# A change to a kernel

A Trainium2 kernel in raw Bass. Each change is traced through the code before it is run; then its result is given, and at the end why.

## The inputs

The reference program's inputs, by name, type and shape:

~~~text
x: float32 [16, 256, 512]
ctx_2048: float32 [16, 256, 512]
L0_attn_Wq: float32 [512, 512]
L0_attn_bq: float32 [512]
L0_attn_Wk: float32 [512, 512]
L0_attn_bk: float32 [512]
L0_attn_Wv: float32 [512, 512]
L0_attn_bv: float32 [512]
L0_attn_Wo: float32 [512, 512]
L0_attn_bo: float32 [512]
L0_attn_slopes: float32 [16]
L0_xattn_ssm_kernel: float32 [32, 512]
L0_xattn_D: float32 [32]
L0_ffn_router_gate: float32 [8, 512]
L0_ffn_expert_gate_up: float32 [8, 512, 512]
L0_ffn_expert_down: float32 [8, 256, 512]
~~~

## The kernel

This version passes the check below. Parts that the changes do not touch are left out, as marked.

~~~python
from contextlib import ExitStack
import concourse.bass as bass
from concourse import mybir
F32 = mybir.dt.float32
BF16 = mybir.dt.bfloat16
I32 = mybir.dt.int32
U32 = mybir.dt.uint32
ALU = mybir.AluOpType
ACT = mybir.ActivationFunctionType
AX_X = mybir.AxisListType.X
P = 128
EPS = 1e-5
ds = bass.ds
RSQRT_MAGIC = 1597463007.0
NEWTON_STEPS = 3
RSTD_OPS = 1 + 4 * NEWTON_STEPS
def wait_apart(engine, semaphore, value, passed):
    engine.wait_ge(semaphore, value)
    engine.sem_inc(passed, 1)
def reciprocal_sqrt(pool, out, variance, var_eps, scratch, step, count, done, passed):
    pool.tensor_scalar(var_eps, variance, EPS, None, ALU.add).then_inc(step, 1)
    wait_apart(pool, step, count + 1, passed)
# ... lines 23 to 32 left out
        last = pool.tensor_tensor(out, out, scratch, ALU.mult)
# ... lines 34 to 37 left out
def build_decoder(nc, x, ctx_t, wq_t, bq, wk_t, bk, wv_t, bv, wo_t, bo, slopes,
                  ssm_kernel, ssm_d, router_t, gate_up, down, out):
    B, T, E = x.shape
    H = slopes.shape[0]
    DH = E // H
    TT = T // P
    EC = E // P
    NT = B * TT
    HPC = P // DH
    Q_SCALE = DH ** -0.5
    SH = ssm_kernel.shape[0]
    SD = T // SH
    NE = router_t.shape[1]
    FI = down.shape[1]
    assert TT == 2 and EC == 4 and HPC == 4 and H == 16 and SD == 8 and B % 2 == 0
    x_tiles = x.rearrange("b (t p) e -> p (b t) e", p=P)
    out_tiles = out.rearrange("b (t p) e -> p (b t) e", p=P)
    with ExitStack() as whole:
        def sem(name):
            return whole.enter_context(nc.semaphore(name))
        def sbuf(name, shape, dt=F32, scope=whole):
            return scope.enter_context(nc.sbuf_tensor(name, shape, dt))
        def psum(name, shape, scope):
            return scope.enter_context(nc.psum_tensor(name, shape, F32))
        passed = sem("passed")
        x_res = sbuf("x_res", [P, NT, E])
# ... lines 64 to 70 left out
        kernel_pad = nc.dram_tensor("kernel_pad", [SH, P + E], F32)
        N_TOK = B * T
        TOP = 2
        N_TILES = TOP * N_TOK // P + NE
        META = 8
        ID, SCORE, EXPERT = 0, 1, 3
        ROW = E + META
        NO_TOKEN = 1.0e6
        sorted_rows = nc.dram_tensor("sorted_rows", [N_TILES * P, ROW], F32)
        expert_out = nc.dram_tensor("expert_out", [TOP * N_TOK, E], F32)
        with ExitStack() as scope:
            def sb(name, shape, dt=F32):
                return sbuf(name, shape, dt, scope)
            stats = sb("stats", [P, TT, 6])
            moments = sb("moments", [P, TT, 2])
            rstd = sb("rstd", [P, TT])
            wq = sb("wq", [P, EC, E])
            wk = sb("wk", [P, EC, E])
            wv = sb("wv", [P, EC, E])
            wo = sb("wo", [P, EC, E])
            bq_col = sb("bq_col", [P, EC])
            bk_col = sb("bk_col", [P, EC])
            bv_row = sb("bv_row", [P, E])
            bo_row = sb("bo_row", [P, E])
            slope_row = sb("slope_row", [P, H])
            dist_i = sb("dist_i", [P, T + P], I32)
            dist = sb("dist", [P, T + P])
            dist_neg = sb("dist_neg", [P, T + P])
            alibi = sb("alibi", [P, H, T + P])
            kernel_row = sb("kernel_row", [SH, P + E])
            free_row = sb("free_row", [P, ROW])
            d_col = sb("d_col", [SH, 1])
            xn_t = sb("xn_t", [P, EC, T])
            q_t = [sb(f"q_t{i}", [P, EC, T]) for i in range(2)]
            k_t = [sb(f"k_t{i}", [P, EC, T]) for i in range(2)]
            v = [sb(f"v{i}", [P, TT, E]) for i in range(2)]
            neg_scores = [sb(f"neg_scores{i}", [P, TT, T]) for i in range(2)]
            probs = [sb(f"probs{i}", [P, TT, T]) for i in range(2)]
# ... lines 109 to 116 left out
            ps_o = psum("ps_o", [P, TT, E], scope)
            ps_proj = psum("ps_proj", [P, 2, E], scope)
            x_load = [sem(f"x_load{i}") for i in range(2)]
            wqkv_load = sem("wqkv_load")
            wo_load = sem("wo_load")
            small_load = sem("small_load")
            kernel_store = sem("kernel_store")
# ... lines 124 to 126 left out
            alibi_step = sem("alibi_step")
            alibi_ready = sem("alibi_ready")
# ... lines 129 to 137 left out
            q_done = sem("q_done")
            q_kept = sem("q_kept")
            k_done = sem("k_done")
            k_kept = sem("k_kept")
# ... lines 142 to 148 left out
            scores_ready = sem("scores_ready")
            max_ready = sem("max_ready")
# ... lines 151 to 156 left out
            def after(k, par):
                return (k, 1) if par == 0 else (k + 1, 0)
            def before(k, par):
                return (k, 0) if par == 1 else (k - 1, 1)
            def batch(k, par):
                return k * 2 + par
            def head(k, par, h):
                return k * (2 * H) + (par * H + h)
            def is_first(k, par, h=0):
                return isinstance(k, int) and k == 0 and par == 0 and h < 2
            def steps(eng, emit):
                emit(0, 0, False, True)
                with eng.Fori(0, B // 2 - 1) as k:
                    emit(k, 1, True, True)
                    emit(k + 1, 0, True, True)
                emit(B // 2 - 1, 1, True, False)
            block = scope.enter_context(nc.Block())
            @block.sync
            def _(sp):
                def load_x(k, par):
                    b = batch(k, par)
                    sp.dma_start(x_res[:, ds(b * TT, TT), :], x_tiles[:, ds(b * TT, TT), :]).then_inc(x_load[par], 16)
                load_x(0, 0)
                for w, src in ((wq, wq_t), (wk, wk_t), (wv, wv_t)):
                    sp.dma_start(w[:], src.rearrange("(c p) f -> p c f", p=P)).then_inc(wqkv_load, 16)
                load_x(0, 1)
                sp.dma_start(wo[:], wo_t.rearrange("(c p) f -> p c f", p=P)).then_inc(wo_load, 16)
                with sp.Fori(1, B // 2) as k:
                    for par in range(2):
                        sp.wait_ge(x_load[par], k * 16)
                        load_x(k, par)
                sp.wait_ge(free_row_step, 2)
                sp.dma_start(sorted_rows.rearrange("(k p) c -> p k c", p=P),
                             free_row[:].unsqueeze(1).to_broadcast([P, N_TILES, ROW])).then_inc(free_rows_store, 16)
                sp.wait_ge(kernel_ready, 3)
                sp.dma_start(kernel_pad[:, :], kernel_row[:]).then_inc(kernel_store, 16)
                sp.wait_ge(kernel_store, 16)
                sp.wait_ge(free_rows_store, 16)
            @block.gpsimd
            def _(pool):
# ... lines 197 to 211 left out
                def rstd_of(k, par):
                    wait_apart(pool, moments_ready, batch(k, par) * TT + TT, passed)
                    reciprocal_sqrt(pool, rstd[:], moments[:, :, 1], var_eps[:, 0:TT], newton[:, 0:TT], rstd_step,
                                    batch(k, par) * RSTD_OPS, rstd_ready, passed)
                def add_output_bias(k, par):
                    b = batch(k, par)
                    pool.wait_ge(small_load, 16 * 7)
                    wait_apart(pool, xn_ready, b * TT + TT, passed)
                    for tt in range(TT):
                        tile = x_res[:, ds(b * TT + tt, 1), :].rearrange("p o e -> p (o e)")
                        pool.tensor_tensor(tile, tile, bo_row[:], ALU.add).then_inc(bias_added, 1)
                rstd_of(0, 0)
                add_output_bias(0, 0)
                def step(k, par, has_before, has_after):
                    if has_after:
                        rstd_of(*after(k, par))
                        add_output_bias(*after(k, par))
                steps(pool, step)
            @block.tensor
            def _(pe):
                def x_transposes(k, par, bank_read, read):
                    b = batch(k, par)
                    pe.wait_ge(xn_ready, b * TT + TT)
                    for half in range(2):
                        if bank_read is not None:
                            pe.wait_ge(bank_read, read + half)
                        for c in range(2):
                            for tt in range(TT):
                                e = 2 * half + c
                                last = pe.transpose(ps_proj[:, half, c * T + tt * P:c * T + tt * P + P],
                                                    xn[:, tt, e * P:e * P + P], ident[:])
                        last.then_inc(xt_done, 1)
                def q_or_k(k, par, half, w, done):
                    b = batch(k, par)
                    if w is wq:
                        pe.wait_ge(xt_kept, b * 2 + 2)
                    else:
                        pe.wait_ge(q_kept, b * EC + (2 * half + 2))
                    for c in range(2):
                        f = 2 * half + c
                        for e in range(EC):
                            last = pe.matmul(ps_proj[:, half, c * T:c * T + T], w[:, e, f * P:f * P + P],
                                             xn_t[:, e, :], start=(e == 0), stop=(e == EC - 1))
                    last.then_inc(done, 1)
                def v_rows(k, par, tt):
                    pe.wait_ge(k_kept, batch(k, par) * EC + (2 * tt + 2))
                    for e in range(EC):
                        last = pe.matmul(ps_proj[:, tt, :], xn_t[:, e, tt * P:tt * P + P], wv[:, e, :],
                                         start=(e == 0), stop=(e == EC - 1))
                    last.then_inc(v_done, 1)
# ... lines 262 to 272 left out
                def output_rows(k, par, tt):
                    pe.wait_ge(ot_kept, batch(k, par) * 2 + 2)
                    for e in range(EC):
                        last = pe.matmul(ps_proj[:, tt, :], o_t[:, e, tt * P:tt * P + P], wo[:, e, :],
                                         start=(e == 0), stop=(e == EC - 1))
                    last.then_inc(wo_done, 1)
                def scores(k, par, h):
                    b = batch(k, par)
                    if h == 0:
                        pe.wait_ge(q_kept, b * EC + EC)
                        pe.wait_ge(k_kept, b * EC + EC)
                    if not is_first(k, par, h):
                        pe.wait_ge(max_ready, head(k, par, h) - 1)
                    r, c = h % HPC, h // HPC
                    for tt in range(TT):
                        last = pe.matmul(ps_scores[h % 2][:, tt, :], q_t[par][DH * r:DH * r + DH, c, tt * P:tt * P + P],
                                         k_t[par][DH * r:DH * r + DH, c, :], start=True, stop=True)
                    last.then_inc(scores_ready, 1)
                def probs_transposes(k, par, h):
                    pe.wait_ge(probs_ready, head(k, par, h) + 1)
                    if not is_first(k, par, h):
                        pe.wait_ge(probs_t_kept[h % 2], batch(k, par) * (H // 2) + h // 2)
                    for jt in range(TT):
                        for tt in range(TT):
                            last = pe.transpose(ps_probs_t[h % 2][:, jt, tt * P:tt * P + P],
                                                probs[h % 2][:, tt, jt * P:jt * P + P], ident[:])
                    last.then_inc(probs_t_ready, 1)
                def pv(k, par, h):
                    b = batch(k, par)
                    if h == 0:
                        pe.wait_ge(v_kept, b * TT + TT)
                        if not is_first(k, par):
                            pe.wait_ge(o_kept, b * TT)
                    pe.wait_ge(probs_t_kept[h % 2], b * (H // 2) + (h // 2 + 1))
                    for tt in range(TT):
                        for jt in range(TT):
                            last = pe.matmul(ps_o[:, tt, h * DH:h * DH + DH], probs_t[h % 2][:, jt, tt * P:tt * P + P],
                                             v[par][:, jt, h * DH:h * DH + DH], start=(jt == 0), stop=(jt == TT - 1))
                    last.then_inc(pv_ready, 1)
                def step(k, par, has_before, has_after):
                    b, prev, nxt = batch(k, par), before(k, par), after(k, par)
                    for h in range(H):
                        if h + 2 < H:
                            scores(k, par, h + 2)
                        elif has_after:
                            scores(*nxt, h + 2 - H)
                        if has_before and h == 2:
                            o_transposes(*prev, b * TT + 1)
                        if has_before and h in (4, 5):
                            output_rows(*prev, h - 4)
                        if has_after and h == 6:
                            if has_before:
                                x_transposes(*nxt, x1_ready, b * TT - TT + 1)
                            else:
                                x_transposes(*nxt, v_kept, 1)
                        if has_after and h in (8, 9):
                            q_or_k(*nxt, h - 8, wq, q_done)
                        if has_after and h in (10, 11):
                            q_or_k(*nxt, h - 10, wk, k_done)
                        if has_after and h in (12, 13):
                            v_rows(*nxt, h - 12)
                        probs_transposes(k, par, h)
                        if h:
                            pv(k, par, h - 1)
                        elif has_before:
                            pv(*prev, H - 1)
# ... lines 339 to 356 left out
            def _(dve):
                def tile_of(k, par, tt):
                    return x_res[:, ds(batch(k, par) * TT + tt, 1), :].rearrange("p o e -> p (o e)")
                def token_stats(k, par):
                    dve.wait_ge(x_load[par], k * 16 + 16)
                    for tt in range(TT):
                        dve.bn_stats(stats[:, tt, :], tile_of(k, par, tt)).then_inc(stats_ready, 1)
                def token_moments(k, par):
                    wait_apart(dve, stats_ready, batch(k, par) * TT + TT, passed)
                    for tt in range(TT):
                        dve.bn_aggr(moments[:, tt, :], stats[:, tt, :]).then_inc(moments_ready, 1)
                def normalise(k, par, tt):
                    dve.wait_ge(rstd_ready, batch(k, par) + 1)
                    dve.tensor_scalar(xn[:, tt, :], tile_of(k, par, tt), moments[:, tt, 0:1], rstd[:, tt:tt + 1],
                                      ALU.subtract, ALU.mult).then_inc(xn_ready, 1)
                def keep_q(k, par, half):
                    dve.wait_ge(q_done, batch(k, par) * 2 + (half + 1))
                    for c in range(2):
                        f = 2 * half + c
                        dve.tensor_scalar(q_t[par][:, f, :], ps_proj[:, half, c * T:c * T + T], bq_col[:, f:f + 1],
                                          Q_SCALE, ALU.add, ALU.mult).then_inc(q_kept, 1)
                def keep_v(k, par, tt):
                    dve.wait_ge(v_done, batch(k, par) * TT + (tt + 1))
                    dve.tensor_tensor(v[par][:, tt, :], ps_proj[:, tt, :], bv_row[:], ALU.add).then_inc(v_kept, 1)
                def score_max(k, par, h):
                    g = head(k, par, h)
                    if not is_first(k, par, h):
                        dve.wait_ge(probs_ready, g - 1)
                    wait_apart(dve, scores_ready, g + 1, passed)
                    for tt in range(TT):
                        last = dve.tensor_tensor_reduce(neg_scores[h % 2][:, tt, :], ps_scores[h % 2][:, tt, :],
                                                        alibi[:, h, P - P * tt:P - P * tt + T], -1.0, 3e38,
                                                        ALU.add, ALU.min, neg_max[par][:, h, tt:tt + 1])
                    last.then_inc(max_ready, 1)
                def keep_probs_t(k, par, h):
                    g = head(k, par, h)
                    dve.wait_ge(probs_t_ready, g + 1)
                    if not is_first(k, par, h):
                        dve.wait_ge(pv_ready, g - 1)
                    dve.tensor_copy(probs_t[h % 2][:], ps_probs_t[h % 2][:]).then_inc(probs_t_kept[h % 2], 1)
# ... lines 397 to 406 left out
                def add_attention(k, par, tt):
                    b = batch(k, par)
                    dve.wait_ge(wo_done, b * TT + (tt + 1))
                    dve.wait_ge(bias_added, b * TT + TT)
                    dve.tensor_tensor(tile_of(k, par, tt), ps_proj[:, tt, :], tile_of(k, par, tt),
                                      ALU.add).then_inc(x1_ready, 1)
# ... lines 413 to 418 left out
                def step(k, par, has_before, has_after):
                    prev, nxt = before(k, par), after(k, par)
                    for h in range(H):
                        if h == 0 and has_before:
                            keep_probs_t(*prev, H - 1)
                        if h and (h - 1) % 2:
                            keep_probs_t(k, par, h - 1)
                        if h + 1 < H:
                            score_max(k, par, h + 1)
                        elif has_after:
                            score_max(*nxt, 0)
                        if has_before and h == 0:
                            keep_o(*prev)
                        if has_before and h in (5, 6):
                            add_attention(*prev, h - 5)
                        if has_before and h == 8:
                            x1_statistics(*prev)
                        if has_after:
                            if h == 1:
                                token_stats(*nxt)
                            if h == 2:
                                token_moments(*nxt)
                            if h in (3, 4):
                                normalise(*nxt, h - 3)
                            if h in (9, 10):
                                keep_q(*nxt, h - 9)
                            if h in (13, 14):
                                keep_v(*nxt, h - 13)
                token_stats(0, 0)
                token_moments(0, 0)
                for tt in range(TT):
# ... lines 450 to 453 left out
                dve.wait_ge(alibi_step, 1)
                dve.tensor_scalar(dist_neg[:], dist[:], -1.0, None, ALU.mult).then_inc(alibi_step, 1)
                dve.wait_ge(alibi_step, 2)
                dve.tensor_tensor(dist_neg[:], dist_neg[:], dist[:], ALU.min).then_inc(alibi_step, 1)
                dve.wait_ge(alibi_step, 3)
                for h in range(H):
                    dve.tensor_scalar(alibi[:, h, :], dist_neg[:], slope_row[:, h:h + 1], None,
                                      ALU.mult).then_inc(alibi_ready, 1)
                dve.tensor_tensor(kernel_row[:, P:P + 1], kernel_row[:, P:P + 1], d_col[:],
                                  ALU.add).then_inc(kernel_ready, 2)
                for half in range(2):
                    keep_q(0, 0, half)
                for tt in range(TT):
                    keep_v(0, 0, tt)
                dve.wait_ge(alibi_ready, H)
                score_max(0, 0, 0)
                steps(dve, step)
                last = (B // 2 - 1, 1)
# ... lines 472 to 477 left out
            def _(act):
                def keep_xt(k, par):
                    for half in range(2):
                        act.wait_ge(xt_done, batch(k, par) * 2 + (half + 1))
                        act.activation(xn_t[:, 2 * half:2 * half + 2, :], ps_proj[:, half, :], ACT.Copy)\
                            .then_inc(xt_kept, 1)
                def keep_k(k, par, half):
                    act.wait_ge(k_done, batch(k, par) * 2 + (half + 1))
                    for c in range(2):
                        f = 2 * half + c
                        act.activation(k_t[par][:, f, :], ps_proj[:, half, c * T:c * T + T], ACT.Identity,
                                       bias=bk_col[:, f:f + 1]).then_inc(k_kept, 1)
                def keep_ot(k, par):
                    for half in range(2):
                        act.wait_ge(ot_done, batch(k, par) * 2 + (half + 1))
                        act.activation(o_t[:, 2 * half:2 * half + 2, :], ps_proj[:, half, :], ACT.Copy)\
                            .then_inc(ot_kept, 1)
                def exponentials(k, par, h):
                    g = head(k, par, h)
                    act.wait_ge(max_ready, g + 1)
                    if not is_first(k, par, h):
                        act.wait_ge(probs_t_ready, g - 1)
                    for tt in range(TT):
                        last = act.activation(probs[h % 2][:, tt, :], neg_scores[h % 2][:, tt, :], ACT.Exp,
                                              bias=neg_max[par][:, h, tt:tt + 1], scale=-1.0,
                                              accum_out=row_sum[par][:, tt, h:h + 1])
                    last.then_inc(probs_ready, 1)
                def keep_probs_t(k, par, h):
                    g = head(k, par, h)
                    act.wait_ge(probs_t_ready, g + 1)
                    if not is_first(k, par, h):
                        act.wait_ge(pv_ready, g - 1)
                    act.activation(probs_t[h % 2][:], ps_probs_t[h % 2][:], ACT.Copy).then_inc(probs_t_kept[h % 2], 1)
                def step(k, par, has_before, has_after):
                    prev, nxt = before(k, par), after(k, par)
                    for h in range(H):
                        if h and (h - 1) % 2 == 0:
                            keep_probs_t(k, par, h - 1)
                        if h + 1 < H:
                            exponentials(k, par, h + 1)
                        elif has_after:
                            exponentials(*nxt, 0)
                        if has_before and h == 3:
                            keep_ot(*prev)
                        if has_after and h == 7:
                            keep_xt(*nxt)
                        if has_after and h in (11, 12):
                            keep_k(*nxt, h - 11)
                keep_xt(0, 0)
                act.wait_ge(small_load, 16 * 7)
                for half in range(2):
                    keep_k(0, 0, half)
                exponentials(0, 0, 0)
                steps(act, step)
                keep_ot(B // 2 - 1, 1)
        GB = B // 2
        GT = GB * TT
        PAIRS = SD * (SD + 1) // 2
        TAP_BUFS = 4
# ... lines 537 to 541 left out
        with ExitStack() as scope:
            def sb(name, shape, dt=F32):
                return sbuf(name, shape, dt, scope)
# ... lines 545 to 567 left out
            Z_START, XT_DONE_START = 1, 1
            def by_head(tile):
                return tile[:, :, :].rearrange("p m (b s i) -> p m b s i", b=GB, s=SH)
# ... lines 571 to 577 left out
            def _(sp):
                for g in range(2):
                    if g:
                        sp.wait_ge(pairs_ready, SH)
                    sp.dma_start(ctx_g[:], ctx_view[:, :, g * GB * T:(g + 1) * GB * T]).then_inc(ctx_load, 16)
                    with sp.Fori(0, SH // TAP_BUFS) as k:
                        for r in range(TAP_BUFS):
                            sp.wait_ge(y_ready, k * TAP_BUFS + (g * SH + r + 1 - TAP_BUFS + Y_START))
                            sp.dma_start(taps[r][:], skewed[ds(k * TAP_BUFS + r, 1), :, :].rearrange("o p c -> p (o c)"))\
                                .then_inc(tap_load[r], 16)
            @block.gpsimd
            def _(pool):
                pool.wait_ge(x1_moments, NT)
                reciprocal_sqrt(pool, all_rstd[:], all_moments[:, :, 1], var_eps[:], newton[:], c_rstd_step, 0, c_rstd, passed)
                for g in range(2):
                    pool.wait_ge(ctx_load, 16 * g + 16)
                    with pool.Fori(0, SH // 2) as k:
                        for par in range(2):
                            pool.wait_ge(y_ready, k * 2 + (g * SH + par + 1 - 2 + Y_START))
                            for col, i, j, n in pair_segments():
                                last = pool.tensor_tensor(pairs[par][:, :, :, col:col + n],
                                                          head_of(ctx_g, k * 2 + par, i, n),
                                                          head_of(ctx_g, k * 2 + par, j, n), ALU.mult)
                            last.then_inc(pairs_ready, 1)
# ... lines 602 to 605 left out
                def x_transposes(g, k, par):
                    n = k * 2 + (par + g * GB)
                    pe.wait_ge(c_xn, n * TT + TT)
                    pe.wait_ge(c_xt_kept, n + (1 - 2 + XT_START))
                    for c in range(EC):
                        for tt in range(TT):
                            last = pe.transpose(ps_y[par][:, c, tt * P:tt * P + P], xn[:, tt, c * P:c * P + P], ident[:])
                    last.then_inc(c_xt_done, 1)
# ... lines 614 to 643 left out
            def _(act):
                act.sem_inc(c_xt_kept, XT_START)
                for g in range(2):
                    with act.Fori(0, GB // 2) as k:
                        for par in range(2):
                            n = k * 2 + (par + g * GB)
                            act.wait_ge(c_xt_done, n + 1 + XT_DONE_START)
                            if g:
                                act.wait_ge(zt_done, GT)
                            act.activation(q_g[:, :, ds(k * (2 * T) + par * T, T)], ps_y[par][:, :, 0:T], ACT.Copy)\
                                .then_inc(c_xt_kept, 1)
# ... lines 655 to 661 left out
                def normalise(g, k):
                    n = k + g * GB
                    dve.wait_ge(c_xt_done, n + XT_DONE_START)
                    for tt in range(TT):
                        t = n * TT + tt
                        dve.tensor_scalar(xn[:, tt, :], row(x_res, t), all_moments[:, ds(t, 1), 0], all_rstd[:, ds(t, 1)],
                                          ALU.subtract, ALU.mult).then_inc(c_xn, 1)
# ... lines 669 to 707 left out
        XROW_BUFS = 4
        RING = 4
        FC = FI // P
        LANES = NT * TOP
        assert NE == 8 and N_TILES % RING == 0 and NT % XROW_BUFS == 0
        with ExitStack() as scope:
            def sb(name, shape, dt=F32):
                return sbuf(name, shape, dt, scope)
# ... lines 716 to 806 left out
            NT_START, TOP_START, HIDDEN_START, DOWN_START, Y_START = 2, 2, 2, 2, 2
            ST_START, META_START = RING, RING
            KEPT_START = 1
            y_view = expert_out.rearrange("(s t p) e -> p s t e", s=TOP, p=P)
            PAIR = 2
            Y_BUFS = 8
            N_PAIRS = NT // PAIR
# ... lines 814 to 834 left out
            def _(sp):
                sp.dma_start(w_router[:], router_t.rearrange("(c p) n -> p c n", p=P)).then_inc(router_load, 16)
                for e in range(NE):
                    sp.dma_start(w_gu[:, e, :, :], gate_up[e].rearrange("(c p) g f -> p c (g f)", p=P)).then_inc(w_load, 16)
                    sp.dma_start(w_down[:, e, :, :], down[e].rearrange("(c p) n -> p c n", p=P)).then_inc(w_load, 16)
                for r in range(XROW_BUFS):
                    sp.wait_ge(scattered[r], NT // XROW_BUFS * TOP * 16)
                with sp.Fori(0, N_TILES // RING) as kk:
                    for r in range(RING):
                        sp.wait_ge(st_done, tile_no(kk, r) + 1 - RING + ST_START)
                        sp.wait_ge(meta_ready, tile_no(kk, r) + 1 - RING + META_START)
                        sp.dma_start(srow[r][:], sorted_rows[ds(tile_no(kk, r) * P, P), :]).then_inc(row_load[r], 16)
                for r in range(RING):
                    sp.wait_ge(y_scattered[r], N_TILES // RING * 16)
                for t in range(N_PAIRS):
                    if t >= Y_BUFS:
                        sp.wait_ge(y_added, (t - Y_BUFS) * TOP + TOP)
                        sp.wait_ge(y_load[t % Y_BUFS], t // Y_BUFS * TOP * 16)
                    for s in range(TOP):
                        sp.dma_start(y_in[t % Y_BUFS][:, s, :, :], y_view[:, s, t * PAIR:t * PAIR + PAIR, :])\
                          .then_inc(y_load[t % Y_BUFS], 16)
            @block.gpsimd
            def _(pool):
                reciprocal_sqrt(pool, all_rstd[:], all_moments[:, :, 1], var_eps[:], newton[:], m_rstd_step, 0, m_rstd,
                                passed)
                pool.iota(token_i[:], pattern=[[P, NT]], base=0, channel_multiplier=1).then_inc(m_consts, 1)
                pool.iota(expert_iota_i[:], pattern=[[1, NE]], base=0, channel_multiplier=0).then_inc(m_consts, 1)
                pool.iota(tile_iota_i[:], pattern=[[1, N_TILES]], base=0, channel_multiplier=0).then_inc(m_consts, 1)
                pool.memset(ones_b[:], 1.0).then_inc(m_consts, 1)
                pool.memset(ones_f[:], 1.0).then_inc(m_consts, 1)
                pool.memset(meta[:], 0.0).then_inc(m_consts, 1)
                pool.wait_ge(m_consts, 6)
                pool.affine_select(out=before_b[:], in_=ones_b[:], compare_op=ALU.is_gt, fill=0.0, base=0,
                                   pattern=[[1, P]], channel_multiplier=-1).then_inc(m_consts, 1)
                with pool.Fori(0, NT // XROW_BUFS) as k:
                    for r in range(XROW_BUFS):
                        wait_apart(pool, xrow_ready, k * XROW_BUFS + (r + 1), passed)
                        for s in range(TOP):
                            pool.indirect_dma_start(
                                out=sorted_rows[:, :], out_offset=bass.IndirectOffsetOnAxis(ap=dest[r][:, s:s + 1], axis=0),
                                in_=xrow[r][:], in_offset=None, bounds_check=N_TILES * P - 1,
                                oob_is_err=False).then_inc(scattered[r], 16)
                with pool.Fori(0, N_TILES // RING) as kk:
                    for r in range(RING):
                        n = tile_no(kk, r)
                        pool.wait_ge(y_ready, n + 1 + Y_START)
                        wait_apart(pool, meta_ready, n + 1 + META_START, passed)
                        pool.indirect_dma_start(
                            out=expert_out[:, :], out_offset=bass.IndirectOffsetOnAxis(ap=back[r][:, 0:1], axis=0),
                            in_=y_row[r][:], in_offset=None, bounds_check=TOP * N_TOK - 1,
                            oob_is_err=False).then_inc(y_scattered[r], 16)
# ... lines 886 to 1011 left out
                def normalise(t, to):
                    return dve.tensor_scalar(to, row(x_res, t), all_moments[:, ds(t, 1), 0], all_rstd[:, ds(t, 1)],
                                             ALU.subtract, ALU.mult)
# ... lines 1015 to 1128 left out
def kernel(x, ctx_2048, L0_attn_Wq, L0_attn_bq, L0_attn_Wk, L0_attn_bk, L0_attn_Wv, L0_attn_bv,
# ... lines 1130 to 1134 left out
    B, T, E = x.shape
# ... lines 1136 to 1151 left out
    for name, a in laid_out.items():
        a = np.ascontiguousarray(a)
        arrays[f"in_{name}"] = a
        args.append(nc.dram_tensor(f"in_{name}", a.shape, mybir.dt.from_np(a.dtype), kind="ExternalInput").ap())
    args.append(nc.dram_tensor("out", (B, T, E), F32, kind="ExternalOutput").ap())
# ... lines 1157 to 1160 left out
~~~

## The check

Each version is built for the chip and then run in the instruction-level simulator with its race detector on. The run must end, and the outputs must be finite and agree with the reference within bounds. A version can fail by a data race, a semaphore race, a deadlock, NaN or inf, wrong values, a read of memory that it has not written, or a refusal by the build. The simulator fills memory that was never written with NaN and refuses most reads of bytes that still belong to an earlier tile.

## Change 1, to the kernel above

~~~diff
--- before.py
+++ after.py
@@ -2,6 +2,7 @@
 import concourse.bass as bass
 from concourse import mybir
 F32 = mybir.dt.float32
+F32R = mybir.dt.float32r
 BF16 = mybir.dt.bfloat16
 I32 = mybir.dt.int32
 U32 = mybir.dt.uint32
@@ -81,6 +82,7 @@
         with ExitStack() as scope:
             def sb(name, shape, dt=F32):
                 return sbuf(name, shape, dt, scope)
+            ALIBI_BUFS = 4
             stats = sb("stats", [P, TT, 6])
             moments = sb("moments", [P, TT, 2])
             rstd = sb("rstd", [P, TT])
@@ -93,16 +95,18 @@
             bv_row = sb("bv_row", [P, E])
             bo_row = sb("bo_row", [P, E])
             slope_row = sb("slope_row", [P, H])
+            slope_scaled = sb("slope_scaled", [P, H])
             dist_i = sb("dist_i", [P, T + P], I32)
             dist = sb("dist", [P, T + P])
             dist_neg = sb("dist_neg", [P, T + P])
-            alibi = sb("alibi", [P, H, T + P])
+            alibi = [sb(f"alibi{i}", [P, T + P]) for i in range(ALIBI_BUFS)]
             kernel_row = sb("kernel_row", [SH, P + E])
             free_row = sb("free_row", [P, ROW])
             d_col = sb("d_col", [SH, 1])
             xn_t = sb("xn_t", [P, EC, T])
-            q_t = [sb(f"q_t{i}", [P, EC, T]) for i in range(2)]
-            k_t = [sb(f"k_t{i}", [P, EC, T]) for i in range(2)]
+            q_hi, q_lo, k_hi, k_lo = [sb(name, [P, EC, T], F32R) for name in ("q_hi", "q_lo", "k_hi", "k_lo")]
+            q_stack = sb("q_stack", [3 * DH, HPC, EC, T], F32R)
+            k_stack = sb("k_stack", [3 * DH, HPC, EC, T], F32R)
             v = [sb(f"v{i}", [P, TT, E]) for i in range(2)]
             neg_scores = [sb(f"neg_scores{i}", [P, TT, T]) for i in range(2)]
             probs = [sb(f"probs{i}", [P, TT, T]) for i in range(2)]
@@ -117,6 +121,8 @@
             ps_o = psum("ps_o", [P, TT, E], scope)
             ps_proj = psum("ps_proj", [P, 2, E], scope)
             x_load = [sem(f"x_load{i}") for i in range(2)]
+            x_rest_load = sem("x_rest_load")
+            stack_load = [sem(f"stack_load{r}") for r in range(HPC)]
             wqkv_load = sem("wqkv_load")
             wo_load = sem("wo_load")
             small_load = sem("small_load")
@@ -162,6 +168,8 @@
                 return k * 2 + par
             def head(k, par, h):
                 return k * (2 * H) + (par * H + h)
+            HEADS = [c * HPC + r for r in range(HPC) for c in range(EC)]
+            STACK_LOADS = 6 * 16
             def is_first(k, par, h=0):
                 return isinstance(k, int) and k == 0 and par == 0 and h < 2
             def steps(eng, emit):
@@ -173,18 +181,16 @@
             block = scope.enter_context(nc.Block())
             @block.sync
             def _(sp):
-                def load_x(k, par):
-                    b = batch(k, par)
-                    sp.dma_start(x_res[:, ds(b * TT, TT), :], x_tiles[:, ds(b * TT, TT), :]).then_inc(x_load[par], 16)
-                load_x(0, 0)
+                def load_x(first, n, loaded):
+                    sp.dma_start(x_res[:, first * TT:(first + n) * TT, :],
+                                 x_tiles[:, first * TT:(first + n) * TT, :]).then_inc(loaded, 16)
+                load_x(0, 1, x_load[0])
                 for w, src in ((wq, wq_t), (wk, wk_t), (wv, wv_t)):
                     sp.dma_start(w[:], src.rearrange("(c p) f -> p c f", p=P)).then_inc(wqkv_load, 16)
-                load_x(0, 1)
+                load_x(1, 1, x_load[1])
                 sp.dma_start(wo[:], wo_t.rearrange("(c p) f -> p c f", p=P)).then_inc(wo_load, 16)
-                with sp.Fori(1, B // 2) as k:
-                    for par in range(2):
-                        sp.wait_ge(x_load[par], k * 16)
-                        load_x(k, par)
+                load_x(2, B // 2 - 2, x_rest_load)
+                load_x(B // 2, B // 2, x_rest_load)
                 sp.wait_ge(free_row_step, 2)
                 sp.dma_start(sorted_rows.rearrange("(k p) c -> p k c", p=P),
                              free_row[:].unsqueeze(1).to_broadcast([P, N_TILES, ROW])).then_inc(free_rows_store, 16)
@@ -220,12 +226,40 @@
                     for tt in range(TT):
                         tile = x_res[:, ds(b * TT + tt, 1), :].rearrange("p o e -> p (o e)")
                         pool.tensor_tensor(tile, tile, bo_row[:], ALU.add).then_inc(bias_added, 1)
+                def head_alibi(k, par, i):
+                    if not (isinstance(k, int) and k == 0 and par == 0 and i < ALIBI_BUFS):
+                        wait_apart(pool, max_ready, head(k, par, i) + (1 - ALIBI_BUFS), passed)
+                    pool.tensor_scalar(alibi[i % ALIBI_BUFS][:], dist_neg[:], slope_scaled[:, HEADS[i]:HEADS[i] + 1], None,
+                                       ALU.mult).then_inc(alibi_ready, 1)
+                def stack(k, par, r, q_part):
+                    b = batch(k, par)
+                    wait_apart(pool, q_kept if q_part else k_kept, b * (2 * EC) + 2 * EC, passed)
+                    if not is_first(k, par):
+                        wait_apart(pool, scores_ready, head(k, par, r * EC) + EC - H, passed)
+                    to, parts = (q_stack, (q_hi, q_lo, q_hi)) if q_part else (k_stack, (k_hi, k_hi, k_lo))
+                    for n, part in enumerate(parts):
+                        pool.dma_start(to[n * DH:n * DH + DH, r, :, :], part[r * DH:r * DH + DH, :, :])\
+                            .then_inc(stack_load[r], 16)
+                STACK_ORDER = [(0, True), (1, True), (0, False), (1, False), (2, True), (2, False), (3, True), (3, False)]
                 rstd_of(0, 0)
+                pool.wait_ge(alibi_step, 4)
+                for i in range(2):
+                    head_alibi(0, 0, i)
                 add_output_bias(0, 0)
+                for r, q_part in STACK_ORDER:
+                    stack(0, 0, r, q_part)
                 def step(k, par, has_before, has_after):
-                    if has_after:
-                        rstd_of(*after(k, par))
-                        add_output_bias(*after(k, par))
+                    for i in range(H):
+                        if i + 2 < H:
+                            head_alibi(k, par, i + 2)
+                        elif has_after:
+                            head_alibi(*after(k, par), i + 2 - H)
+                        if has_after and i == 1:
+                            rstd_of(*after(k, par))
+                        if has_after and i == 5:
+                            add_output_bias(*after(k, par))
+                        if has_after and i >= H - 8:
+                            stack(*after(k, par), *STACK_ORDER[i - (H - 8)])
                 steps(pool, step)
             @block.tensor
             def _(pe):
@@ -246,7 +280,7 @@
                     if w is wq:
                         pe.wait_ge(xt_kept, b * 2 + 2)
                     else:
-                        pe.wait_ge(q_kept, b * EC + (2 * half + 2))
+                        pe.wait_ge(q_kept, b * (2 * EC) + (4 * half + 4))
                     for c in range(2):
                         f = 2 * half + c
                         for e in range(EC):
@@ -254,7 +288,7 @@
                                              xn_t[:, e, :], start=(e == 0), stop=(e == EC - 1))
                     last.then_inc(done, 1)
                 def v_rows(k, par, tt):
-                    pe.wait_ge(k_kept, batch(k, par) * EC + (2 * tt + 2))
+                    pe.wait_ge(k_kept, batch(k, par) * (2 * EC) + (4 * tt + 4))
                     for e in range(EC):
                         last = pe.matmul(ps_proj[:, tt, :], xn_t[:, e, tt * P:tt * P + P], wv[:, e, :],
                                          start=(e == 0), stop=(e == EC - 1))
@@ -278,15 +312,14 @@
                     last.then_inc(wo_done, 1)
                 def scores(k, par, h):
                     b = batch(k, par)
-                    if h == 0:
-                        pe.wait_ge(q_kept, b * EC + EC)
-                        pe.wait_ge(k_kept, b * EC + EC)
+                    r, c = h // EC, h % EC
+                    if c == 0:
+                        pe.wait_ge(stack_load[r], b * STACK_LOADS + STACK_LOADS)
                     if not is_first(k, par, h):
                         pe.wait_ge(max_ready, head(k, par, h) - 1)
-                    r, c = h % HPC, h // HPC
                     for tt in range(TT):
-                        last = pe.matmul(ps_scores[h % 2][:, tt, :], q_t[par][DH * r:DH * r + DH, c, tt * P:tt * P + P],
-                                         k_t[par][DH * r:DH * r + DH, c, :], start=True, stop=True)
+                        last = pe.matmul(ps_scores[h % 2][:, tt, :], q_stack[:, r, c, tt * P:tt * P + P],
+                                         k_stack[:, r, c, :], start=True, stop=True)
                     last.then_inc(scores_ready, 1)
                 def probs_transposes(k, par, h):
                     pe.wait_ge(probs_ready, head(k, par, h) + 1)
@@ -304,10 +337,11 @@
                         if not is_first(k, par):
                             pe.wait_ge(o_kept, b * TT)
                     pe.wait_ge(probs_t_kept[h % 2], b * (H // 2) + (h // 2 + 1))
+                    features = slice(HEADS[h] * DH, HEADS[h] * DH + DH)
                     for tt in range(TT):
                         for jt in range(TT):
-                            last = pe.matmul(ps_o[:, tt, h * DH:h * DH + DH], probs_t[h % 2][:, jt, tt * P:tt * P + P],
-                                             v[par][:, jt, h * DH:h * DH + DH], start=(jt == 0), stop=(jt == TT - 1))
+                            last = pe.matmul(ps_o[:, tt, features], probs_t[h % 2][:, jt, tt * P:tt * P + P],
+                                             v[par][:, jt, features], start=(jt == 0), stop=(jt == TT - 1))
                     last.then_inc(pv_ready, 1)
                 def step(k, par, has_before, has_after):
                     b, prev, nxt = batch(k, par), before(k, par), after(k, par)
@@ -316,21 +350,21 @@
                             scores(k, par, h + 2)
                         elif has_after:
                             scores(*nxt, h + 2 - H)
-                        if has_before and h == 2:
+                        if has_before and h == 1:
                             o_transposes(*prev, b * TT + 1)
-                        if has_before and h in (4, 5):
-                            output_rows(*prev, h - 4)
-                        if has_after and h == 6:
+                        if has_before and h in (2, 3):
+                            output_rows(*prev, h - 2)
+                        if has_after and h == 4:
                             if has_before:
                                 x_transposes(*nxt, x1_ready, b * TT - TT + 1)
                             else:
                                 x_transposes(*nxt, v_kept, 1)
-                        if has_after and h in (8, 9):
-                            q_or_k(*nxt, h - 8, wq, q_done)
-                        if has_after and h in (10, 11):
-                            q_or_k(*nxt, h - 10, wk, k_done)
-                        if has_after and h in (12, 13):
-                            v_rows(*nxt, h - 12)
+                        if has_after and h in (5, 6):
+                            q_or_k(*nxt, h - 5, wq, q_done)
+                        if has_after and h in (7, 8):
+                            q_or_k(*nxt, h - 7, wk, k_done)
+                        if has_after and h in (9, 10):
+                            v_rows(*nxt, h - 9)
                         probs_transposes(k, par, h)
                         if h:
                             pv(k, par, h - 1)
@@ -358,7 +392,10 @@
                 def tile_of(k, par, tt):
                     return x_res[:, ds(batch(k, par) * TT + tt, 1), :].rearrange("p o e -> p (o e)")
                 def token_stats(k, par):
-                    dve.wait_ge(x_load[par], k * 16 + 16)
+                    if isinstance(k, int) and k == 0:
+                        dve.wait_ge(x_load[par], 16)
+                    else:
+                        dve.wait_ge(x_rest_load, 32)
                     for tt in range(TT):
                         dve.bn_stats(stats[:, tt, :], tile_of(k, par, tt)).then_inc(stats_ready, 1)
                 def token_moments(k, par):
@@ -370,11 +407,27 @@
                     dve.tensor_scalar(xn[:, tt, :], tile_of(k, par, tt), moments[:, tt, 0:1], rstd[:, tt:tt + 1],
                                       ALU.subtract, ALU.mult).then_inc(xn_ready, 1)
                 def keep_q(k, par, half):
+                    n = batch(k, par) * (2 * EC) + half * 4
                     dve.wait_ge(q_done, batch(k, par) * 2 + (half + 1))
+                    if half == 0 and not is_first(k, par):
+                        for r in range(HPC):
+                            dve.wait_ge(stack_load[r], batch(k, par) * STACK_LOADS)
                     for c in range(2):
                         f = 2 * half + c
-                        dve.tensor_scalar(q_t[par][:, f, :], ps_proj[:, half, c * T:c * T + T], bq_col[:, f:f + 1],
-                                          Q_SCALE, ALU.add, ALU.mult).then_inc(q_kept, 1)
+                        dve.tensor_scalar(q_hi[:, f, :], ps_proj[:, half, c * T:c * T + T], bq_col[:, f:f + 1], None,
+                                          ALU.add).then_inc(q_kept, 1)
+                    for c in range(2):
+                        f = 2 * half + c
+                        dve.wait_ge(q_kept, n + (1 + c))
+                        dve.scalar_tensor_tensor(q_lo[:, f, :], ps_proj[:, half, c * T:c * T + T], bq_col[:, f:f + 1],
+                                                 q_hi[:, f, :], ALU.add, ALU.subtract).then_inc(q_kept, 1)
+                def keep_k_lo(k, par, half):
+                    n = batch(k, par) * (2 * EC) + half * 4
+                    for c in range(2):
+                        f = 2 * half + c
+                        dve.wait_ge(k_kept, n + (2 + c))
+                        dve.scalar_tensor_tensor(k_lo[:, f, :], ps_proj[:, half, c * T:c * T + T], bk_col[:, f:f + 1],
+                                                 k_hi[:, f, :], ALU.add, ALU.subtract).then_inc(k_kept, 1)
                 def keep_v(k, par, tt):
                     dve.wait_ge(v_done, batch(k, par) * TT + (tt + 1))
                     dve.tensor_tensor(v[par][:, tt, :], ps_proj[:, tt, :], bv_row[:], ALU.add).then_inc(v_kept, 1)
@@ -382,10 +435,11 @@
                     g = head(k, par, h)
                     if not is_first(k, par, h):
                         dve.wait_ge(probs_ready, g - 1)
+                    dve.wait_ge(alibi_ready, g + 1)
                     wait_apart(dve, scores_ready, g + 1, passed)
                     for tt in range(TT):
                         last = dve.tensor_tensor_reduce(neg_scores[h % 2][:, tt, :], ps_scores[h % 2][:, tt, :],
-                                                        alibi[:, h, P - P * tt:P - P * tt + T], -1.0, 3e38,
+                                                        alibi[h % ALIBI_BUFS][:, P - P * tt:P - P * tt + T], -Q_SCALE, 3e38,
                                                         ALU.add, ALU.min, neg_max[par][:, h, tt:tt + 1])
                     last.then_inc(max_ready, 1)
                 def keep_probs_t(k, par, h):
@@ -429,21 +483,22 @@
                             score_max(*nxt, 0)
                         if has_before and h == 0:
                             keep_o(*prev)
-                        if has_before and h in (5, 6):
-                            add_attention(*prev, h - 5)
-                        if has_before and h == 8:
+                        if has_before and h in (3, 4):
+                            add_attention(*prev, h - 3)
+                        if has_before and h == 12:
                             x1_statistics(*prev)
                         if has_after:
-                            if h == 1:
+                            if h == 0:
                                 token_stats(*nxt)
-                            if h == 2:
                                 token_moments(*nxt)
-                            if h in (3, 4):
-                                normalise(*nxt, h - 3)
-                            if h in (9, 10):
-                                keep_q(*nxt, h - 9)
-                            if h in (13, 14):
-                                keep_v(*nxt, h - 13)
+                            if h in (2, 3):
+                                normalise(*nxt, h - 2)
+                            if h in (6, 7):
+                                keep_q(*nxt, h - 6)
+                            if h in (8, 9):
+                                keep_k_lo(*nxt, h - 8)
+                            if h in (10, 11):
+                                keep_v(*nxt, h - 10)
                 token_stats(0, 0)
                 token_moments(0, 0)
                 for tt in range(TT):
@@ -455,17 +510,15 @@
                 dve.tensor_scalar(dist_neg[:], dist[:], -1.0, None, ALU.mult).then_inc(alibi_step, 1)
                 dve.wait_ge(alibi_step, 2)
                 dve.tensor_tensor(dist_neg[:], dist_neg[:], dist[:], ALU.min).then_inc(alibi_step, 1)
-                dve.wait_ge(alibi_step, 3)
-                for h in range(H):
-                    dve.tensor_scalar(alibi[:, h, :], dist_neg[:], slope_row[:, h:h + 1], None,
-                                      ALU.mult).then_inc(alibi_ready, 1)
+                dve.tensor_scalar(slope_scaled[:], slope_row[:], 1 / Q_SCALE, None, ALU.mult).then_inc(alibi_step, 1)
                 dve.tensor_tensor(kernel_row[:, P:P + 1], kernel_row[:, P:P + 1], d_col[:],
                                   ALU.add).then_inc(kernel_ready, 2)
                 for half in range(2):
                     keep_q(0, 0, half)
+                for half in range(2):
+                    keep_k_lo(0, 0, half)
                 for tt in range(TT):
                     keep_v(0, 0, tt)
-                dve.wait_ge(alibi_ready, H)
                 score_max(0, 0, 0)
                 steps(dve, step)
                 last = (B // 2 - 1, 1)
@@ -481,11 +534,16 @@
                         act.wait_ge(xt_done, batch(k, par) * 2 + (half + 1))
                         act.activation(xn_t[:, 2 * half:2 * half + 2, :], ps_proj[:, half, :], ACT.Copy)\
                             .then_inc(xt_kept, 1)
-                def keep_k(k, par, half):
+                def keep_k_hi(k, par, half):
                     act.wait_ge(k_done, batch(k, par) * 2 + (half + 1))
+                    if half == 0 and not is_first(k, par):
+                        for r in range(HPC):
+                            act.wait_ge(stack_load[r], batch(k, par) * STACK_LOADS)
+                    if half:
+                        act.wait_ge(k_kept, batch(k, par) * (2 * EC) + 4)
                     for c in range(2):
                         f = 2 * half + c
-                        act.activation(k_t[par][:, f, :], ps_proj[:, half, c * T:c * T + T], ACT.Identity,
+                        act.activation(k_hi[:, f, :], ps_proj[:, half, c * T:c * T + T], ACT.Identity,
                                        bias=bk_col[:, f:f + 1]).then_inc(k_kept, 1)
                 def keep_ot(k, par):
                     for half in range(2):
@@ -500,7 +558,7 @@
                     for tt in range(TT):
                         last = act.activation(probs[h % 2][:, tt, :], neg_scores[h % 2][:, tt, :], ACT.Exp,
                                               bias=neg_max[par][:, h, tt:tt + 1], scale=-1.0,
-                                              accum_out=row_sum[par][:, tt, h:h + 1])
+                                              accum_out=row_sum[par][:, tt, HEADS[h]:HEADS[h] + 1])
                     last.then_inc(probs_ready, 1)
                 def keep_probs_t(k, par, h):
                     g = head(k, par, h)
@@ -517,16 +575,16 @@
                             exponentials(k, par, h + 1)
                         elif has_after:
                             exponentials(*nxt, 0)
-                        if has_before and h == 3:
+                        if has_before and h == 1:
                             keep_ot(*prev)
-                        if has_after and h == 7:
+                        if has_after and h == 4:
                             keep_xt(*nxt)
-                        if has_after and h in (11, 12):
-                            keep_k(*nxt, h - 11)
+                        if has_after and h in (8, 9):
+                            keep_k_hi(*nxt, h - 8)
                 keep_xt(0, 0)
                 act.wait_ge(small_load, 16 * 7)
                 for half in range(2):
-                    keep_k(0, 0, half)
+                    keep_k_hi(0, 0, half)
                 exponentials(0, 0, 0)
                 steps(act, step)
                 keep_ot(B // 2 - 1, 1)
~~~

### Trace

1. Hunks in order.
 - `F32R` is a new dtype name. `ALIBI_BUFS = 4`.
 - SBUF: `slope_scaled` is added, `alibi` becomes four [P, 384] buffers, and `q_t`/`k_t` become `q_hi, q_lo, k_hi, k_lo` plus `q_stack` and `k_stack` of [96, 4, 4, 256].
 - Semaphores: `x_rest_load` and four `stack_load[r]` are added.
 - `HEADS` and `STACK_LOADS = 96` are added.
 - SP: four x loads replace the loop.
 - Pool: `head_alibi`, `stack`, and a per-head `step`.
 - PE: `q_kept`/`k_kept` count 8 per batch, `scores` uses the stacks, `pv` uses `features`, and work moves to earlier heads.
 - DVE: `token_stats` waits, `keep_q` hi/lo, `keep_k_lo`, `score_max`, schedule, startup.
 - ACT: `keep_k_hi`, the `row_sum` index, schedule.

2. Space. With E = 512 and T = 256, `alibi` goes from 24576 to 6144 bytes. The hi/lo tiles take 16384, as `q_t`/`k_t` did. The stacks add 32768 and `slope_scaled` 64. Net growth is 14400 bytes per partition. Several tiles are not printed, so the total cannot be formed.

3. x loads. `load_x(2, B // 2 - 2, ...)` covers batches 2 to B/2-1, and the other covers B/2 to B-1. Can a partial count release a reader? Batches 0 and 1 have int k = 0 and wait on their own `x_load[par]` for 16. All others, k being a loop expression, run `dve.wait_ge(x_rest_load, 32)`, the full count of both DMAs. The regions are disjoint and each of these waits takes its semaphore's full count, so the removed `sp.wait_ge` guarded nothing still needed.

4. Who writes `slope_scaled` and `dist_neg` before Pool reads? DVE writes `dist_neg` at `alibi_step` 2 and 3, then `slope_scaled` at 4. Pool waits `alibi_step, 4`. The removed wait for 3 guarded the sixteen DVE alibi products, which are gone; `slope_scaled` does not read `dist_neg`. The `slope_row` load wait is in left-out lines, as is the one for `d_col`.

5. Alibi ring. Heads 0 to 3 of the first batch take no wait. Head 4 waits `max_ready` ≥ 4+1-4 = 1, so head 0 has read buffer 0. Batch 1 head 0 waits 16-3 = 13, so head 12 is done; 16 is a multiple of 4, so the buffers agree. The reader has `dve.wait_ge(alibi_ready, g + 1)`.

6. `q_kept`. For n = 8b+4·half, the two hi writes reach n+2, and the lo writes wait n+1 and n+2 before reading `q_hi`. The total per batch is 8. PE's wk matmul waits 8b+4 or 8b+8, so both hi and lo reads of that `ps_proj` bank are finished before it is overwritten.

7. `k_kept` has two incrementing engines. Can a wait be met by the wrong one? ACT half 0 brings 8b+2; DVE waits n+2, then gives 3; its second waits n+3 and gives 4; ACT half 1 runs `act.wait_ge(k_kept, ... + 4)`, giving 5 and 6; DVE gives 7 and 8. Each value has one possible source. The next batch's ACT writes follow `k_done`, which PE issues after `v_rows` waited for 8b+8. The chain also keeps ACT and DVE off one `ps_proj` bank at once, and `v_rows` waits 4·tt+4 before rewriting it.

8. Stack DMAs. Each r gets three q and three k copies, 96 counts. `scores` waits for 96b+96, the full total. The Trainium skill warns that intermediate counts of DMAs sharing a semaphore prove nothing; no intermediate count is used. Overwriting slot r waits `scores_ready` ≥ 16(b+1)+4r+4-16 = 16b+4r+4, the four old heads. Overwriting `q_hi`/`q_lo` and `k_hi` waits for all four `stack_load[r]` at 96·batch; `k_lo` follows on DVE after `keep_q`'s same waits. Early q copies of the new batch could raise the count beside ACT's wait, but they follow scores that already saw 96·batch, so they cannot satisfy it falsely.

9. Operands. The DMA from an F32R source is a casting one, which the Trainium skill allows only on the GpSimd path; `pool.dma_start` is that path. Each moves [32, 4, 256], with partitions only in dim 0. The matmul contracts 96 partitions from 0, both sides F32R, with 256 output columns in fp32. `scalar_tensor_tensor` has one PSUM tensor input. Pool's `tensor_scalar` touches SBUF only. The exact rounding of F32R is not stated by the Trainium skill; the hi/lo split is meant to recover it.

10. Arithmetic. Parts (hi, lo, hi) against (hi, hi, lo) give hi·hi + lo·hi + hi·lo. The score is unscaled, alibi carries 1/`Q_SCALE`, and the reduce scales by `-Q_SCALE`. Position h has r = h//4, c = h%4, and true head 4c+r, matching `HEADS` in alibi, `features` and `row_sum`. `neg_max` stays by position at both ends.

11. Deadlock, startup. Pool: rstd, `alibi_step` 4, two alibis, bias, stacks. DVE reaches the alibi steps after normalise, then `keep_q`, `keep_k_lo`, `keep_v`. ACT half 1 needs DVE half 0 lo, which needs only ACT half 0. Stacks need counts 8 and 8, all before `score_max`. PE's prologue is partly left out.

12. Deadlock, middle step, early heads. DVE h=0 gives moments; Pool i=1 gives alibi 3, then rstd; DVE h=2 normalises. PE h=1 `o_transposes` needs `keep_o` from DVE h=0, whose `pv` is at PE h=0. ACT h=1 `keep_ot`, PE h=2,3 `output_rows`, DVE h=3,4 `add_attention`, PE h=4 `x_transposes` with `x1_ready` 2b-1 and 2b. DVE h=4 needs scores 5, issued at PE h=3. No cycle.

13. Later heads. PE h=5 wq follows ACT h=4; DVE h=6,7 `keep_q`; PE h=7,8 wk; ACT h=8 hi(0), DVE h=8 lo(0), ACT h=9 hi(1), DVE h=9 lo(1); PE h=9,10 `v_rows`. ACT h=9 first needs max 10, which DVE h=9 issues before lo(1). Pool i=8 stalls on `q_kept` having already issued alibi 10; DVE h=7 needs only alibi 8. Pool i=10 stalls on `k_kept` with alibi 12 out, while DVE h=9 needs alibi 10. Pool i=14 waits score 15, which needs max 13 and alibi 13 from i=11; the next batch's alibi 0 precedes it. PE h=14 needs `stack_load[0]`, issued at i=8 and 10. The last step has no after-work.

14. Moved reuse. `token_stats` at h=0 overwrites `stats`, whose last readers raised `moments_ready`; Pool waits for that before it raises `rstd_ready`, which DVE's earlier `normalise` waited for. `x1_statistics` is partly left out; its cyclic place after `token_moments` is kept. `xn` is rewritten at h=2 after DVE's earlier `keep_q` saw `q_done`, so the transposes are finished. `v[par]` is rewritten at h=10 after `keep_o` saw the old batch's last `pv`.

15. Weighing. No printed line gives a fault. Residual doubt lies in F32R rules and the unseen space total. The riskiest access is refilling `q_stack[:, r]` while scores run, closed by `wait_apart(pool, scores_ready, head(k, par, r * EC) + EC - H, passed)`. A pass is expected.

Verdict before the run: it passes the check (chance of passing: 77 in 100).

### Result

The version passed the check.

## Why change 1 passed

A near version was refused by the build:

~~~text
ValueError: only gpsimd can initiate dmas that cast (dtypes that differ, or float32r to float32r), but attempted to cast in_=AP(tensor=SBTensorHandle(name='q_hi', shape=VecI64([128, 4, 256]), dtype=dt.float32r, base_partition=0, manual_sbuf_range=None, manual_base_name=None, donated_from=None), offset=0, ap=[[1024, 32], [256, 4], [1, 256]], const_val=None, runtime_checks=(), dep_tracking_offset=None) to out=AP(tensor=SBTensorHandle(name='q_stack', shape=VecI64([96, 4, 4, 256]), dtype=dt.float32r, base_partition=0, manual_sbuf_range=None, manual_base_name=None, donated_from=None), offset=0, ap=[[4096, 32], [256, 4], [1, 256]], const_val=None, runtime_checks=(), dep_tracking_offset=None)
[cut]
~~~

From that version to this one (the hunks that bear on the fault; 4 others are left out):

~~~diff
--- before.py
+++ after.py
@@ -185,15 +185,4 @@
                     sp.dma_start(x_res[:, first * TT:(first + n) * TT, :],
                                  x_tiles[:, first * TT:(first + n) * TT, :]).then_inc(loaded, 16)
-                def stack_heads(k, par):
-                    b = batch(k, par)
-                    sp.wait_ge(q_kept, b * (2 * EC) + 2 * EC)
-                    sp.wait_ge(k_kept, b * (2 * EC) + 2 * EC)
-                    for r in range(HPC):
-                        if not is_first(k, par):
-                            sp.wait_ge(scores_ready, head(k, par, r * EC) + EC - H)
-                        for stack, parts in ((q_stack, (q_hi, q_lo, q_hi)), (k_stack, (k_hi, k_hi, k_lo))):
-                            for n, part in enumerate(parts):
-                                sp.dma_start(stack[n * DH:n * DH + DH, r, :, :], part[r * DH:r * DH + DH, :, :])\
-                                  .then_inc(stack_load[r], 16)
                 load_x(0, 1, x_load[0])
                 for w, src in ((wq, wq_t), (wk, wk_t), (wv, wv_t)):
@@ -201,8 +190,6 @@
                 load_x(1, 1, x_load[1])
                 sp.dma_start(wo[:], wo_t.rearrange("(c p) f -> p c f", p=P)).then_inc(wo_load, 16)
-                stack_heads(0, 0)
                 load_x(2, B // 2 - 2, x_rest_load)
                 load_x(B // 2, B // 2, x_rest_load)
-                stack_heads(0, 1)
                 sp.wait_ge(free_row_step, 2)
                 sp.dma_start(sorted_rows.rearrange("(k p) c -> p k c", p=P),
@@ -210,7 +197,4 @@
                 sp.wait_ge(kernel_ready, 3)
                 sp.dma_start(kernel_pad[:, :], kernel_row[:]).then_inc(kernel_store, 16)
-                with sp.Fori(1, B // 2) as k:
-                    for par in range(2):
-                        stack_heads(k, par)
                 sp.wait_ge(kernel_store, 16)
                 sp.wait_ge(free_rows_store, 16)
@@ -248,4 +232,14 @@
                     pool.tensor_scalar(alibi[i % ALIBI_BUFS][:], dist_neg[:], slope_scaled[:, HEADS[i]:HEADS[i] + 1], None,
                                        ALU.mult).then_inc(alibi_ready, 1)
+                def stack(k, par, r, q_part):
+                    b = batch(k, par)
+                    wait_apart(pool, q_kept if q_part else k_kept, b * (2 * EC) + 2 * EC, passed)
+                    if not is_first(k, par):
+                        wait_apart(pool, scores_ready, head(k, par, r * EC) + EC - H, passed)
+                    to, parts = (q_stack, (q_hi, q_lo, q_hi)) if q_part else (k_stack, (k_hi, k_hi, k_lo))
+                    for n, part in enumerate(parts):
+                        pool.dma_start(to[n * DH:n * DH + DH, r, :, :], part[r * DH:r * DH + DH, :, :])\
+                            .then_inc(stack_load[r], 16)
+                STACK_ORDER = [(0, True), (1, True), (0, False), (1, False), (2, True), (2, False), (3, True), (3, False)]
                 rstd_of(0, 0)
                 pool.wait_ge(alibi_step, 4)
@@ -253,4 +247,6 @@
                     head_alibi(0, 0, i)
                 add_output_bias(0, 0)
+                for r, q_part in STACK_ORDER:
+                    stack(0, 0, r, q_part)
                 def step(k, par, has_before, has_after):
                     for i in range(H):
@@ -263,4 +259,6 @@
                         if has_after and i == 5:
                             add_output_bias(*after(k, par))
+                        if has_after and i >= H - 8:
+                            stack(*after(k, par), *STACK_ORDER[i - (H - 8)])
                 steps(pool, step)
             @block.tensor
@@ -486,21 +484,20 @@
                         if has_before and h == 0:
                             keep_o(*prev)
-                        if has_before and h in (4, 5):
-                            add_attention(*prev, h - 4)
-                        if has_before and h == 8:
+                        if has_before and h in (3, 4):
+                            add_attention(*prev, h - 3)
+                        if has_before and h == 12:
                             x1_statistics(*prev)
                         if has_after:
-                            if h == 1:
+                            if h == 0:
                                 token_stats(*nxt)
-                            if h == 2:
                                 token_moments(*nxt)
-                            if h in (4, 5):
-                                normalise(*nxt, h - 4)
+                            if h in (2, 3):
+                                normalise(*nxt, h - 2)
+                            if h in (6, 7):
+                                keep_q(*nxt, h - 6)
                             if h in (8, 9):
-                                keep_q(*nxt, h - 8)
+                                keep_k_lo(*nxt, h - 8)
                             if h in (10, 11):
-                                keep_k_lo(*nxt, h - 10)
-                            if h in (12, 13):
-                                keep_v(*nxt, h - 12)
+                                keep_v(*nxt, h - 10)
                 token_stats(0, 0)
                 token_moments(0, 0)
~~~

The likeliest place to break is the new copy of `q_hi`, `q_lo`, `k_hi` and `k_lo` into `q_stack` and `k_stack`. All six tiles are `F32R`, so source and destination have the same dtype and the copy looks like a plain move. The Trainium skill says otherwise: a float32r source is read as float32, so a float32r destination always casts, and a casting DMA may be issued only from GpSimd.

The passing version issues each copy with `pool.dma_start(to[n * DH:n * DH + DH, r, :, :], part[r * DH:r * DH + DH, :, :])`. The near version issued the same slices with `sp.dma_start(stack[...], part[...])` inside `stack_heads`. Its build stopped with "only gpsimd can initiate dmas that cast (dtypes that differ, or float32r to float32r)". The message names `q_hi` to `q_stack`, so the pair is certain, and message and skill agree.

Moving the copies to Pool also places them among `head_alibi` and `rstd_of`, where a stall could block the alibi ring. `head_alibi` comes first in each trip, so alibi 12 is already issued when `i` = 10 waits on `k_kept`, while DVE at `h` = 9 needs alibi 10. The pass is consistent with this; another order was not run.

The trace in hindsight. Step 9 decided it by checking which engine may issue the F32R copy. Its sentence "The DMA from an F32R source is a casting one" is true of these copies, but it names the source, while it is the float32r destination that makes them cast. Step 11 says that DVE's half 0 lo write, for which ACT half 1 waits, "needs only ACT half 0", which is incomplete: in `dve`, both `keep_q(0, 0, half)` calls also precede `keep_k_lo(0, 0, half)`. The other counts recompute: 14400 bytes, 96 per `stack_load[r]`, 16b+4r+4, alibi 12 against 10. Steps 4, 11, 12 and 14 rest partly on left-out lines (load waits, PE's prologue, `o_transposes`, `keep_o`, `x1_statistics`). The result settles the space total and the F32R rules for the build and simulator. A chip was not run.

To carry over. When a change introduces float32r tiles filled by DMA, check the issuing engine even if both ends have that dtype: a float32r destination counts as a cast and must be issued from GpSimd.
